# A change to a kernel

A Trainium2 kernel in raw Bass. Each change is traced through the code before it is run; then its result is given, and at the end why.

## The inputs

From the reference program:

~~~python
kernel_name = 'mk_gnn_resnorm_d4_gnn_r32_e0c849'
~~~

The reference program's inputs, by name, type and shape:

~~~text
x: float32 [625, 256]
src: int32 [10625]
dst: int32 [10625]
edge_attr_256: float32 [10625, 256]
edge_attr_32: float32 [10625, 32]
L0_gnn_W_gcn: float32 [256, 256]
L0_gnn_b_gcn: float32 [256]
L0_gnn_Wih_e: float32 [40, 256]
L0_gnn_Whh_e: float32 [40, 10]
L0_gnn_bih_e: float32 [40]
L0_gnn_bhh_e: float32 [40]
L0_gnn_Wih_d: float32 [1024, 10]
L0_gnn_Whh_d: float32 [1024, 256]
L0_gnn_bih_d: float32 [1024]
L0_gnn_bhh_d: float32 [1024]
L1_gnn_W1: float32 [256, 256]
L1_gnn_b1: float32 [256]
L1_gnn_W2: float32 [256, 256]
L1_gnn_b2: float32 [256]
L1_gnn_bn1_gamma: float32 [256]
L1_gnn_bn1_beta: float32 [256]
L1_gnn_bn1_mean: float32 [256]
L1_gnn_bn1_var: float32 [256]
L1_gnn_bn2_gamma: float32 [256]
L1_gnn_bn2_beta: float32 [256]
L1_gnn_bn2_mean: float32 [256]
L1_gnn_bn2_var: float32 [256]
L2_gnn_Wq: float32 [256, 256]
L2_gnn_Wk: float32 [256, 256]
L2_gnn_Wv: float32 [256, 256]
L2_gnn_Wo_w: float32 [256, 256]
L2_gnn_Wo_b: float32 [256]
L2_gnn_ln1_g: float32 [256]
L2_gnn_ln1_b: float32 [256]
L2_gnn_ln2_g: float32 [256]
L2_gnn_ln2_b: float32 [256]
L2_gnn_ffn_w1: float32 [256, 512]
L2_gnn_ffn_b1: float32 [512]
L2_gnn_ffn_w2: float32 [512, 256]
L2_gnn_ffn_b2: float32 [256]
L3_gnn_g1_Wl: float32 [256, 256]
L3_gnn_g1_Wr: float32 [256, 256]
L3_gnn_g1_We: float32 [32, 256]
L3_gnn_g1_att: float32 [8, 32]
L3_gnn_g1_b: float32 [256]
L3_gnn_g2_Wl: float32 [256, 256]
L3_gnn_g2_Wr: float32 [256, 256]
L3_gnn_g2_We: float32 [32, 256]
L3_gnn_g2_att: float32 [8, 32]
L3_gnn_g2_b: float32 [256]
L3_gnn_n1_g: float32 [256]
L3_gnn_n1_b: float32 [256]
L3_gnn_n2_g: float32 [256]
L3_gnn_n2_b: float32 [256]
L3_gnn_n3_g: float32 [256]
L3_gnn_n3_b: float32 [256]
L3_gnn_ff_W1: float32 [256, 1024]
L3_gnn_ff_b1: float32 [1024]
L3_gnn_ff_W2: float32 [1024, 256]
L3_gnn_ff_b2: float32 [256]
~~~

## The kernel

This version passes the check below. Parts that the changes do not touch are left out, as marked.

~~~python
from contextlib import ExitStack
import concourse.bass as bass
from concourse import mybir
F32 = mybir.dt.float32
F16 = mybir.dt.float16
BF16 = mybir.dt.bfloat16
I32 = mybir.dt.int32
ALU = mybir.AluOpType
ACT = mybir.ActivationFunctionType
AX = mybir.AxisListType.X
P = 128
N = 625
Q = 125
NC = N // Q
E = 10625
T = E // Q
F = 256
KF = F // P
EF = 32
HE = 10
# ... lines 21 to 23 left out
U = 5
# ... lines 25 to 30 left out
KS = 106
# ... lines 32 to 37 left out
VEC_AT = {name: sum(VEC_BLOCKS[v] for v in VECS[:i]) for i, name in enumerate(VECS)}
# ... lines 39 to 41 left out
class Phase:
# ... lines 43 to 50 left out
    def sb(self, name, shape, dt=F32):
        return self.ctx.enter_context(self.nc.sbuf_tensor(f"{self.name}_{name}", shape, dt))
    def ps(self, name, shape):
        return self.ctx.enter_context(self.nc.psum_tensor(f"{self.name}_{name}", shape, F32))
    def sem(self, name):
        handle = self.nc.alloc_semaphore(f"{self.name}_{name}")
        Phase.used.append(handle)
        return handle
# ... lines 59 to 65 left out
def vec(mem, name):
    at = VEC_AT[name]
    return mem.vecs[:, at:at + VEC_BLOCKS[name]]
# ... lines 69 to 71 left out
        block = ph.block()
        @block.sync
        def _(sp):
            for to, of in pairs[0::2]:
                sp.dma_start(to, of).then_inc(loaded, 16)
            sp.wait_ge(loaded, 16 * len(pairs))
        @block.scalar
        def _(act):
            for to, of in pairs[1::2]:
                act.dma_start(to, of).then_inc(loaded, 16)
def dense(nc, x, w, out, k_blocks, m_blocks, func, bias=None, scale=1.0):
    with Phase(nc, "dense") as ph:
        product = ph.ps("product", [P, 2, 1024])
        product_ready, evacuated = ph.sem("product_ready"), ph.sem("evacuated")
        block = ph.block()
        @block.tensor
        def _(pe):
            for m in range(m_blocks):
                if m >= 2:
                    pe.wait_ge(evacuated, m - 1)
                for a, b in PIECES:
                    for k in range(k_blocks):
                        last = pe.matmul(product[:, m % 2, a:b], w[:, k, m * P:(m + 1) * P], x[:, k, a:b],
                                         start=(k == 0), stop=(k == k_blocks - 1))
                last.then_inc(product_ready, 1)
        @block.scalar
        def _(act):
            for m in range(m_blocks):
                act.wait_ge(product_ready, m + 1)
                act.activation(out[:, m, 0:N], product[:, m % 2, 0:N], func, scale=scale,
                               bias=0.0 if bias is None else bias[:, m:m + 1]).then_inc(evacuated, 1)
def node_major(nc, x, w, out, cols):
    with Phase(nc, "nodes") as ph:
        product = ph.ps("product", [P, 2, 512])
        product_ready, evacuated = ph.sem("product_ready"), ph.sem("evacuated")
        block = ph.block()
        @block.tensor
        def _(pe):
            for c in range(NC):
                if c >= 2:
                    pe.wait_ge(evacuated, c - 1)
                for k in range(KF):
                    last = pe.matmul(product[0:Q, c % 2, 0:cols], x[:, k, c * Q:(c + 1) * Q], w[:, k, 0:cols],
                                     start=(k == 0), stop=(k == KF - 1))
                last.then_inc(product_ready, 1)
        @block.vector
        def _(dve):
            for c in range(NC):
                dve.wait_ge(product_ready, c + 1)
                dve.tensor_copy(out[:, c, 0:cols], product[0:Q, c % 2, 0:cols]).then_inc(evacuated, 1)
def layer_norm(nc, mem, x, out, gain=None, shift=None):
    with Phase(nc, "ln") as ph:
        mean, var = ph.ps("mean", [P, 1024]), ph.ps("var", [P, 1024])
# ... lines 125 to 128 left out
        block = ph.block()
        @block.tensor
        def _(pe):
            for a, b in PIECES:
                for k in range(KF):
                    last = pe.matmul(mean[:, a:b], mem.averager[:], x[:, k, a:b], start=(k == 0), stop=(k == KF - 1))
            last.then_inc(mean_ready, 1)
            pe.wait_ge(squares_ready, KF)
            for a, b in PIECES:
                for k in range(KF):
                    last = pe.matmul(var[:, a:b], mem.averager[:], squares[:, k, a:b], start=(k == 0), stop=(k == KF - 1))
            last.then_inc(var_ready, 1)
        @block.scalar
        def _(act):
            for k in range(KF):
                act.wait_ge(centred_ready, k + 1)
                act.activation(squares[:, k, :], centred[:, k, :], ACT.Square).then_inc(squares_ready, 1)
            act.wait_ge(var_ready, 1)
            act.activation(rstd[:], var[:, 0:N], ACT.Sqrt, bias=mem.eps[:, 0:1]).then_inc(std_ready, 1)
        @block.vector
        def _(dve):
            dve.wait_ge(mean_ready, 1)
            for k in range(KF):
                dve.tensor_tensor(centred[:, k, :], x[:, k, :], mean[:, 0:N], ALU.subtract).then_inc(centred_ready, 1)
# ... lines 153 to 156 left out
            for k in range(KF):
                dve.tensor_tensor(out[:, k, :], centred[:, k, :], rstd[:], ALU.mult).then_inc(normed, 1)
            if gain is not None:
                for k in range(KF):
                    dve.wait_ge(normed, k + 1)
                    dve.tensor_scalar(out[:, k, :], out[:, k, :], gain[:, k:k + 1], shift[:, k:k + 1], ALU.mult, ALU.add)
def setup(nc, mem, d):
    load(nc, [(mem.src[:], d["src"]), (mem.dst[:], d["dst"]), (mem.averager[:], d["averager"]), (mem.vecs[:], d["vecs"]),
              (mem.x[:], d["x"])])
    with Phase(nc, "count") as ph:
# ... lines 167 to 170 left out
        low = [ph.ps(f"low{c}", [P, 512]) for c in range(NC)]
        high = ph.ps("high", [P, 2, 512])
        REST = N - 512
        iota_ready, node_ready, index_ready = ph.sem("iota_ready"), ph.sem("node_ready"), ph.sem("index_ready")
        hot_ready, counted, zeroed = ph.sem("hot_ready"), ph.sem("counted"), ph.sem("zeroed")
        block = ph.block()
        def rest(c):
            return high[0:Q, c // 4, (c % 4) * REST:(c % 4 + 1) * REST]
        @block.gpsimd
        def _(pool):
            pool.iota(node_i[:], pattern=[[1, N]], base=0, channel_multiplier=0).then_inc(iota_ready, 1)
        @block.vector
        def _(dve):
            dve.memset(mem.eps[:], EPS)
            for c in range(NC):
                dve.memset(low[c][:], 0.0).then_inc(zeroed, 1)
            dve.memset(high[:], 0.0).then_inc(zeroed, 1)
            dve.tensor_copy(src_f[0:Q, :], mem.src[:]).then_inc(index_ready, 1)
            dve.tensor_copy(dst_f[0:Q, :], mem.dst[:]).then_inc(index_ready, 1)
            dve.wait_ge(iota_ready, 1)
            dve.tensor_copy(node[:], node_i[:]).then_inc(node_ready, 1)
            dve.wait_ge(node_ready, 1)
            dve.wait_ge(index_ready, 2)
            with dve.Fori(0, T // U) as i:
                t = i * U
                for u in range(U):
                    dve.wait_ge(counted, t + u + 1)
                    dve.tensor_scalar(src_hot[0:Q, u, :], node[0:Q, :], src_f[0:Q, bass.ds(t + u, 1)], None,
                                      ALU.is_equal)
                    dve.tensor_scalar(mem.dst_hot[:, bass.ds(t * N + u * N, N)], node[0:Q, :],
                                      dst_f[0:Q, bass.ds(t + u, 1)], None, ALU.is_equal).then_inc(hot_ready, 1)
        @block.tensor
        def _(pe):
            pe.sem_inc(counted, U)
            pe.wait_ge(zeroed, NC + 1)
            with pe.Fori(0, T // U) as i:
                t = i * U
                for u in range(U):
                    pe.wait_ge(hot_ready, t + u + 1)
                    for c in range(NC):
                        rows = src_hot[0:Q, u, c * Q:(c + 1) * Q]
                        pe.matmul(low[c][0:Q, :], rows, mem.dst_hot[:, bass.ds(t * N + u * N, 512)],
                                  start=False, stop=False, skip_group_check=True)
                        last = pe.matmul(rest(c), rows, mem.dst_hot[:, bass.ds(t * N + (u * N + 512), REST)],
                                         start=False, stop=False, skip_group_check=True)
                    last.then_inc(counted, 1)
        @block.scalar
        def _(act):
            act.wait_ge(counted, T + U)
            for c in range(NC):
                act.activation(mem.counts[:, c, 0:512], low[c][0:Q, :], ACT.Copy)
                act.activation(mem.counts[:, c, 512:N], rest(c), ACT.Copy)
def edge_sums(nc, mem, d, agg):
    with Phase(nc, "sums") as ph:
        rows = ph.sb("rows", [Q, U, F])
        index = ph.sb("index", [Q, U], I32)
        index_ready, gathers = ph.sem("index_ready"), ph.sem("gathers")
        prev_row, dst_row = ph.sb("prev_row", [P, U * Q], I32), ph.sb("dst_row", [P, U * Q], I32)
        keep = ph.sb("keep", [P, U * Q])
# ... lines 230 to 237 stand in the diff
        REST = N - 512
        slot = (0, 1, 0, 1, 2)
        load(nc, [(next_dst[:], d["dst_next"]), (identity[:], d["identity"][:, 0, 0:P])])
# ... lines 241 to 252 stand in the diff
                sp.wait_ge(keep_used, i + 1)
                for to, of in ((dst_row, d["dst_row"]), (prev_row, d["prev_row"])):
                    sp.dma_start(to[:], of[:, bass.ds(i * (U * Q), U * Q)].partition_broadcast(P)).then_inc(rows_loaded, 16)
        @block.gpsimd
        def _(pool):
            with pool.Fori(0, T // U) as i:
                t = i * U
                for u in range(U):
                    pool.wait_ge(turned_ready, t + u + 1)
                    pool.tensor_copy(index[:, u:u + 1], mem.src[:, bass.ds(t + u, 1)]).then_inc(index_ready, 1)
                    pool.wait_ge(index_ready, t + u + 1)
                    pool.sem_inc(gathers, 1)
                    pool.indirect_dma_start(rows[:, u, :], None, d["x_table"],
                                            bass.IndirectOffsetOnAxis(ap=index[:, u:u + 1], axis=0)
# ... lines 267 to 342 stand in the diff
    with Phase(nc, "gcn") as g:
        w_gcn, w_enc = g.sb("w_gcn", [P, KF, F]), g.sb("w_enc", [P, KF, P])
        b_enc = g.sb("b_enc", [P, 2])
        agg, hid = g.sb("agg", [P, KF, N]), g.sb("hid", [P, KF, N])
        xe = g.sb("xe", [P, N])
        load(nc, [(w_gcn[:], d["w_gcn"]), (w_enc[:], d["w_enc"]), (b_enc[:], d["b_enc"])])
        edge_sums(nc, mem, d, agg)
        dense(nc, agg, w_gcn, hid, KF, KF, ACT.Relu, vec(mem, 'L0_gnn_b_gcn'))
        with Phase(nc, "xe") as ph:
            product = ph.ps("product", [P, 1024])
            product_ready, bias_ready, xe_ready, hi_ready = (ph.sem(n) for n in ("product_ready", "bias_ready", "xe_ready", "hi_ready"))
            cleared = ph.sem("cleared")
            block = ph.block()
            @block.tensor
            def _(pe):
                for a, b in PIECES:
                    for k in range(KF):
                        last = pe.matmul(product[:, a:b], w_enc[:, k, :], hid[:, k, a:b], start=(k == 0), stop=(k == KF - 1))
                last.then_inc(product_ready, 1)
            @block.vector
            def _(dve):
                dve.tensor_tensor(b_enc[:, 0:1], b_enc[:, 0:1], b_enc[:, 1:2], ALU.add).then_inc(bias_ready, 1)
                dve.memset(mem.xe_parts[:], 0.0).then_inc(cleared, 1)
                dve.wait_ge(cleared, 1)
                dve.memset(mem.xe_parts[96:P, 1:, 0:1], H_SCALE).then_inc(cleared, 1)
                dve.wait_ge(product_ready, 1)
                dve.wait_ge(bias_ready, 1)
                dve.tensor_scalar(xe[:], product[:, 0:N], b_enc[:, 0:1], XE_MAX, ALU.add, ALU.min).then_inc(xe_ready, 1)
                dve.wait_ge(xe_ready, 1)
                dve.tensor_scalar(xe[:], xe[:], -XE_MAX, None, ALU.max).then_inc(xe_ready, 1)
                dve.wait_ge(xe_ready, 2)
                dve.wait_ge(cleared, 2)
                rows = slice(64, 64 + 4 * HE)
                dve.tensor_copy(mem.xe_parts[rows, 0:N, 0], xe[rows, :]).then_inc(hi_ready, 1)
                dve.wait_ge(hi_ready, 1)
                dve.tensor_tensor(mem.xe_parts[rows, 0:N, 1], xe[rows, :], mem.xe_parts[rows, 0:N, 0], ALU.subtract)
def lstm_weights(nc, d, rec_parts, in_parts):
    with Phase(nc, "weights") as g:
        w_rec, w_in, w_in2 = g.sb("w_rec", [P, KF, 4 * F]), g.sb("w_in", [P, 12, P]), g.sb("w_in2", [P, 12, P])
        part = g.sb("part", [P, 12, P], F16)
        part2 = g.sb("part2", [P, 12, P], F16)
        rows = g.sb("rows", [P, 2])
        load(nc, [(w_rec[:], d["w_rec"]), (w_in[:], d["w_in"]), (w_in2[:], d["w_in2"]), (rows[:], d["part_rows"])])
        with Phase(nc, "parts") as ph:
            scaled, hi_ready, lo_ready = ph.sem("scaled"), ph.sem("hi_ready"), ph.sem("lo_ready")
            block = ph.block()
            @block.vector
            def _(dve):
                dve.tensor_tensor(w_in[:], w_in[:], w_in2[:], ALU.add).then_inc(scaled, 1)
                dve.wait_ge(scaled, 1)
                for lo, hi, s in ((0, 2, W_SCALE), (2, 3, 2 * W_SCALE), (3, 4, W_SCALE)):
                    dve.tensor_scalar(w_rec[:, :, lo * F:hi * F], w_rec[:, :, lo * F:hi * F], s, None, ALU.mult).then_inc(scaled, 1)
                    dve.tensor_scalar(w_in[:, 3 * lo:3 * hi, :], w_in[:, 3 * lo:3 * hi, :], s, None, ALU.mult).then_inc(scaled, 1)
                dve.wait_ge(scaled, 7)
                dve.tensor_copy(rec_parts[:, :, 0, :], w_rec[:]).then_inc(hi_ready, 1)
                dve.tensor_copy(part[:], w_in[:]).then_inc(hi_ready, 1)
                dve.wait_ge(hi_ready, 2)
                dve.tensor_tensor(rec_parts[:, :, 1, :], w_rec[:], rec_parts[:, :, 0, :], ALU.subtract)
                dve.tensor_tensor(part2[:], w_in[:], part[:], ALU.subtract).then_inc(lo_ready, 1)
                dve.wait_ge(lo_ready, 1)
                dve.tensor_scalar(part2[:], part2[:], rows[:, 1:2], None, ALU.mult).then_inc(lo_ready, 1)
                dve.wait_ge(lo_ready, 2)
                dve.scalar_tensor_tensor(out=in_parts[:].rearrange("p g m -> p (g m)"), in0=part[:].rearrange("p g m -> p (g m)"),
                                         scalar=rows[:, 0:1], in1=part2[:].rearrange("p g m -> p (g m)"),
                                         op0=ALU.mult, op1=ALU.add)
def lstms(nc, mem, d):
    with Phase(nc, "lstm") as ph:
# ... lines 410 to 419 left out
        ps_ifg = ph.ps("ps_ifg", [P, 3, 512])
        ps_o = ph.ps("ps_o", [P, 3, 512])
# ... lines 422 to 429 left out
        bank = (0, 1, 0, 1, 2)
        block = ph.block()
        @block.tensor
        def _(pe):
            pe.wait_ge(cleared, 4)
            with pe.Fori(0, STEPS // U) as i:
                t = i * U
                for u in range(U):
# ... lines 438 to 441 left out
                    for gate in range(4):
                        for j in range(KF):
                            pe.matmul(column(gate, j), w_in[0:KS, 3 * gate + j, :], inputs[0:KS, (u - 1) % U, :],
                                      start=(gate in (0, 3) and j == 0), stop=False, skip_group_check=True)
                    pe.wait_ge(h_ready, t + u + 1)
                    for part_of in (range(3), range(3, 4)):
                        for gate in part_of:
                            for j in range(KF):
                                for k in range(KF):
                                    for part in range(2):
                                        m = gate * F + j * P
                                        pe.matmul(column(gate, j), w_rec[:, k, part, m:m + P], h_parts[:, k, :],
                                                  start=False, stop=False, skip_group_check=True)
# ... lines 455 to 457 left out
                        for gate in part_of:
                            last = pe.matmul(column(gate, 2), w_in[0:KS, 3 * gate + 2, :], inputs[0:KS, u, :],
                                             start=False, stop=False, skip_group_check=True)
                        last.then_inc(ifg_ready if part_of[0] == 0 else o_ready, 1)
        @block.scalar
        def _(act):
            with act.Fori(0, STEPS // U) as i:
                t = i * U
                for u in range(U):
                    act.wait_ge(sums_ready, t + u + 1)
                    act.activation(act_ifg_c[:, 0:9], gates[:], ACT.Tanh, scale=0.5 / G_SCALE).then_inc(ifg_acted, 1)
                    act.wait_ge(o_sums_ready, t + u + 1)
                    act.activation(act_o[:], gates_o[:], ACT.Tanh, scale=0.5 / G_SCALE).then_inc(o_acted, 1)
                    act.wait_ge(cell_ready, t + u + 1)
                    act.activation(tanh_c[:], act_ifg_c[:, 9:12], ACT.Tanh, scale=0.5).then_inc(tanh_c_ready, 1)
        @block.vector
        def _(dve):
# ... lines 475 to 479 left out
            dve.sem_inc(h_ready, 1)
            dve.sem_inc(z_ready, 1)
            dve.sem_inc(xe_filled, U - 1)
            dve.sem_inc(h_kept, U)
            with dve.Fori(0, STEPS // U) as i:
                t = i * U
                for u in range(U):
                    n = t + u + 1
                    dve.wait_ge(ifg_ready, n)
                    dve.tensor_reduce(gates[:], ps_ifg[:, bank[u], 0:18].rearrange("p (g two) -> p g two", two=2), AX,
                                      ALU.add).then_inc(sums_ready, 1)
                    dve.wait_ge(o_ready, n)
                    dve.tensor_reduce(gates_o[:], ps_o[:, bank[u], 0:6].rearrange("p (g two) -> p g two", two=2), AX,
                                      ALU.add).then_inc(o_sums_ready, 1)
                    dve.wait_ge(ifg_acted, n)
                    dve.scalar_tensor_tensor(out=terms[:], in0=act_ifg_c[:, 0:6], scalar=1.0, in1=act_ifg_c[:, 6:12],
                                             op0=ALU.add, op1=ALU.mult).then_inc(terms_ready, 1)
                    dve.wait_ge(terms_ready, n)
                    dve.scalar_tensor_tensor(out=act_ifg_c[:, 9:12], in0=terms[:, 3:6], scalar=0.5, in1=terms[:, 0:3],
                                             op0=ALU.mult, op1=ALU.add).then_inc(cell_ready, 1)
                    dve.wait_ge(o_acted, n)
                    dve.tensor_scalar(o_scaled[:], act_o[:], 1.0, H_SCALE / 2, ALU.add, ALU.mult).then_inc(o_scaled_ready, 1)
# ... lines 502 to 504 left out
                    dve.tensor_tensor(h_parts[:, :, 0], o_scaled[:, 0:2], tanh_c[:, 0:2], ALU.mult).then_inc(h_hi_ready, 1)
                    dve.tensor_tensor(h_ring[:, u, :], o_scaled[:], tanh_c[:], ALU.mult).then_inc(h32_ready, 1)
                    dve.wait_ge(h32_ready, n)
                    dve.wait_ge(h_hi_ready, n)
                    dve.tensor_tensor(h_parts[:, :, 1], h_ring[:, u, 0:2], h_parts[:, :, 0], ALU.subtract).then_inc(h_ready, 1)
# ... lines 510 to 512 left out
                    dve.tensor_tensor(z_lo, h_ring[0:64, u, 2:3], z_hi, ALU.subtract).then_inc(z_ready, 1)
        @block.gpsimd
        def _(pool):
            pool.wait_ge(cleared, 4)
            with pool.Fori(0, STEPS // U) as i:
                t = i * U
                for u in range(U):
                    pool.wait_ge(h32_ready, t + u + 1)
                    pool.wait_ge(xe_filled, t + (u + U - 1))
                    pool.tensor_copy(mem.h_all[:, :, bass.ds(t + u, 1)], h_ring[:, u, 0:2].rearrange("p (k one) -> p k one", one=1)).then_inc(h_kept, 1)
                    pool.wait_ge(o_ready, t + u + 1)
                    pool.wait_ge(h_kept, t + (u + U + 1))
                    pool.tensor_copy(inputs[64:KS, (u - 1) % U, :],
                                     mem.xe_parts[64:KS, bass.ds(t + (u + U - 1), 1), :].rearrange("p one two -> p (one two)")).then_inc(xe_filled, 1)
def residual_scaled(nc, x, y, out, scale, at=0):
    with Phase(nc, "res") as ph:
        block = ph.block()
        @block.vector
        def _(dve):
            for k in range(KF):
                dve.scalar_tensor_tensor(out=out[:, k, :], in0=y[:, k, at:at + N], scalar=scale, in1=x[:, k, :],
                                         op0=ALU.mult, op1=ALU.add)
def add_into(nc, out, x, y):
    with Phase(nc, "add") as ph:
        block = ph.block()
        @block.vector
        def _(dve):
            dve.tensor_tensor(out[:], x[:], y[:], ALU.add)
# ... lines 541 to 543 left out
        block = ph.block()
        @block.sync
        def _(sp):
            sp.dma_start(table.rearrange("(c p) f -> p c f", p=Q), nodes[:]).then_inc(stored, 16)
            sp.wait_ge(stored, 16)
def batch_norm_fixed(nc, mem, x, out, pfx):
    mean, var, gamma, beta = (vec(mem, pfx + n) for n in ("_mean", "_var", "_gamma", "_beta"))
    with Phase(nc, "bn") as ph:
        scale = ph.sb("scale", [P, KF])
        std_ready, scale_ready, scaled = ph.sem("std_ready"), ph.sem("scale_ready"), ph.sem("scaled")
        block = ph.block()
        @block.scalar
        def _(act):
            act.activation(scale[:], var, ACT.Sqrt, bias=mem.eps[:, 0:1]).then_inc(std_ready, 1)
        @block.vector
        def _(dve):
            dve.wait_ge(std_ready, 1)
            dve.reciprocal(scale[:], scale[:]).then_inc(scale_ready, 1)
            dve.wait_ge(scale_ready, 1)
            dve.tensor_tensor(scale[:], scale[:], gamma, ALU.mult).then_inc(scale_ready, 1)
            dve.wait_ge(scale_ready, 2)
            for k in range(KF):
                dve.tensor_scalar(out[:, k, :], x[:, k, :], mean[:, k:k + 1], scale[:, k:k + 1], ALU.subtract,
                                  ALU.mult).then_inc(scaled, 1)
            for k in range(KF):
                dve.wait_ge(scaled, k + 1)
                dve.tensor_scalar(out[:, k, :], out[:, k, :], beta[:, k:k + 1], None, ALU.add)
def gin_messages(nc, mem, d, agg):
    with Phase(nc, "gin") as ph:
        rows, attr = ph.sb("rows", [Q, U, F]), ph.sb("attr", [Q, U, F])
        index = ph.sb("index", [Q, U], I32)
        message, parts = ph.sb("message", [Q, U, F]), ph.sb("parts", [Q, U, 2, F], F16)
        low, high = ph.ps("low", [P, KF, 512]), ph.ps("high", [P, 512])
        REST = N - 512
        zeroed, index_ready, message_ready, hi_ready, parts_ready, added = (ph.sem(n) for n in (
            "zeroed", "index_ready", "message_ready", "hi_ready", "parts_ready", "added"))
        gathers = ph.sem("gathers")
        gathered = [ph.sem(f"gathered{u}") for u in range(U)]
        loaded = [ph.sem(f"loaded{u}") for u in range(U)]
        block = ph.block()
        @block.sync
        def _(sp):
            with sp.Fori(0, T // U) as i:
                t = i * U
                for u in range(U):
                    sp.wait_ge(message_ready, t + u + 1)
                    sp.dma_start(attr[:, u, :], d["edge_attr"][:, bass.ds((t + u) * F, F)]).then_inc(loaded[u], 16)
        @block.gpsimd
        def _(pool):
            with pool.Fori(0, T // U) as i:
                t = i * U
                for u in range(U):
                    pool.wait_ge(message_ready, t + u + 1)
                    pool.tensor_copy(index[:, u:u + 1], mem.src[:, bass.ds(t + u, 1)]).then_inc(index_ready, 1)
                    pool.wait_ge(index_ready, t + u + 1)
                    pool.sem_inc(gathers, 1)
                    pool.indirect_dma_start(rows[:, u, :], None, mem.table,
                                            bass.IndirectOffsetOnAxis(ap=index[:, u:u + 1], axis=0)).then_inc(gathered[u], 16)
        @block.vector
        def _(dve):
            dve.memset(low[:], 0.0).then_inc(zeroed, 1)
            dve.memset(high[:], 0.0).then_inc(zeroed, 1)
            dve.sem_inc(message_ready, U)
            dve.sem_inc(added, U)
            with dve.Fori(0, T // U) as i:
                t = i * U
                for u in range(U):
                    dve.wait_ge(gathered[u], i * 16 + 16)
                    dve.wait_ge(loaded[u], i * 16 + 16)
                    dve.wait_ge(added, t + u + 1)
                    dve.tensor_tensor(message[:, u, :], rows[:, u, :], attr[:, u, :], ALU.add).then_inc(message_ready, 1)
                    dve.wait_ge(hi_ready, t + u + 1)
                    dve.scalar_tensor_tensor(out=parts[:, u, 1, :], in0=message[:, u, :], scalar=0.0, in1=parts[:, u, 0, :],
                                             op0=ALU.max, op1=ALU.subtract).then_inc(parts_ready, 1)
        @block.scalar
        def _(act):
            with act.Fori(0, T // U) as i:
                t = i * U
                for u in range(U):
                    act.wait_ge(message_ready, t + u + (U + 1))
                    act.activation(parts[:, u, 0, :], message[:, u, :], ACT.Relu).then_inc(hi_ready, 1)
            act.wait_ge(added, T + U)
            act.activation(agg[:, :, 0:512], low[:], ACT.Copy)
            act.activation(agg[:, :, 512:N], high[:, 0:KF * REST].rearrange("p (k n) -> p k n", k=KF), ACT.Copy)
        @block.tensor
        def _(pe):
            pe.wait_ge(zeroed, 2)
            with pe.Fori(0, T // U) as i:
                t = i * U
                for u in range(U):
                    pe.wait_ge(parts_ready, t + u + 1)
# ... lines 635 to 642 left out
def layer_gin(nc, mem, d):
    with Phase(nc, "l1") as g:
        identity, w1, w2 = (g.sb(n, [P, KF, F]) for n in ("identity", "w1", "w2"))
# ... lines 646 to 659 left out
def attention(nc, mem, d, q, k_, v, out):
    NEG = -1e30
    with Phase(nc, "att") as g:
# ... lines 663 to 667 left out
        identity = g.sb("identity", [P, P])
        load(nc, [(minus_head[:], d["minus_head"]), (identity[:], d["identity"][:, 0, 0:P])])
        with Phase(nc, "mask") as ph:
            turned = ph.ps("turned", [P, 2, 1024])
            turned_ready, evacuated = ph.sem("turned_ready"), ph.sem("evacuated")
            block = ph.block()
            @block.tensor
            def _(pe):
                for c in range(NC):
                    if c >= 2:
                        pe.wait_ge(evacuated, c - 1)
                    for s in range(NC):
                        at = (512 if s == NC - 1 else 0) + (0 if s == NC - 1 else s * Q)
                        ins = pe.transpose(turned[0:Q, c % 2, at:at + Q], mem.counts[:, s, c * Q:(c + 1) * Q], identity[0:Q, 0:Q])
                    ins.then_inc(turned_ready, 1)
            @block.vector
            def _(dve):
                dve.memset(v_ones[:, :, :, HD:2 * HD], 1.0)
                for c in range(NC):
                    dve.tensor_copy(v_ones[:, c, :, 0:HD], v[:, c, :].rearrange("p (h e) -> p h e", h=HEADS))
                for c in range(NC):
                    dve.wait_ge(turned_ready, c + 1)
                    for a, b, at in ((0, 4 * Q, 0), (4 * Q, N, 512)):
                        ins = dve.tensor_scalar(no_edge[:, c, a:b], turned[0:Q, c % 2, at:at + b - a], 0.0, NEG,
                                                ALU.is_equal, ALU.mult)
                    ins.then_inc(evacuated, 1)
        with Phase(nc, "top") as ph:
            scores = ph.ps("scores", [P, 3, 1024])
            rows = ph.ps("rows", [HEADS, 1024])
# ... lines 697 to 700 left out
            def _(pe):
# ... lines 702 to 713 left out
                for c in range(NC):
                    at = 512 if c == NC - 1 else c * Q
# ... lines 716 to 718 left out
            def _(dve):
                n = 0
                for c in range(NC):
                    for h in range(HEADS):
# ... lines 723 to 725 left out
                        dve.tensor_tensor_reduce(out=scratch[:, n % 2, :], in0=scores[0:Q, n % 3, 0:N], in1=no_edge[:, c, :],
                                                 scale=1.0, scalar=0.0, op0=ALU.add, op1=ALU.max,
# ... lines 728 to 733 left out
        with Phase(nc, "mix") as ph:
            scores = ph.ps("scores", [P, 2, 1024])
            mixed = ph.ps("mixed", [2 * HD, 2, 1024])
            low, weight = ph.sb("low", [Q, 2, N]), ph.sb("weight", [Q, 2, N])
# ... lines 738 to 769 left out
            def _(act):
                for n in range(len(todo)):
                    act.wait_ge(low_ready, n + 1)
                    act.activation(low[:, n % 2, :], low[:, n % 2, :], ACT.Exp).then_inc(exp_ready, 1)
# ... lines 774 to 822 left out
def loop_attributes(nc, mem, d, loop_ea):
    with Phase(nc, "loops") as ph:
        attr = ph.sb("attr", [Q, U, EF])
        parts = ph.sb("parts", [Q, U, 2, 2 * EF], F16)
        total = ph.ps("total", [2 * EF, 1024])
        inverse = ph.sb("inverse", [EF, N])
        zeroed, loaded, attr_used, hi_ready, parts_ready, added, inverse_ready = (ph.sem(n) for n in (
            "zeroed", "loaded", "attr_used", "hi_ready", "parts_ready", "added", "inverse_ready"))
        block = ph.block()
        @block.sync
        def _(sp):
            with sp.Fori(0, T // U) as i:
                sp.wait_ge(attr_used, i + 1)
                sp.dma_start(attr[:], d["small_attr"][:, bass.ds(i * (U * EF), U * EF)].rearrange("p (u f) -> p u f", u=U)
                             ).then_inc(loaded, 16)
# ... lines 838 to 859 left out
        def _(pe):
            pe.wait_ge(zeroed, 3)
            with pe.Fori(0, T // U) as i:
                t = i * U
                pe.wait_ge(parts_ready, i + 1)
                for u in range(U):
                    for part in range(2):
                        for a, b in PIECES:
                            ins = pe.matmul(total[:, a:b], parts[:, u, part, :], mem.dst_hot[:, bass.ds((t + u) * N + a, b - a)],
                                            start=False, stop=False, skip_group_check=True)
                ins.then_inc(added, 1)
# ... lines 871 to 885 left out
        block = ph.block()
        @block.sync
        def _(sp):
            with sp.Fori(0, T // U) as i:
                sp.wait_ge(attr_used, i + 1)
                sp.dma_start(attr[:, 0:U * Q], d["small_attr_t"][:, bass.ds(i * (U * Q), U * Q)]).then_inc(attr_loaded, 16)
# ... lines 892 to 941 left out
def run_maxima(nc, mem, d, scores, top):
    NEG = -1e30
    G = U * Q
    with Phase(nc, "maxima") as ph:
        next_dst, last = ph.sb("next_dst", [Q, T], I32), ph.sb("last", [Q, T])
        dst_row, prev_row = ph.sb("dst_row", [HEADS, G], I32), ph.sb("prev_row", [HEADS, G], I32)
# ... lines 948 to 950 left out
        ends, parts = ph.sb("ends", [Q, U, HEADS]), ph.sb("parts", [Q, U, 72], F16)
        flags = ph.sb("flags", [Q, U, HEADS])
        runs, some = ph.sb("runs", [HEADS, N]), ph.sb("some", [HEADS, N])
        identity = ph.sb("identity", [P, P])
        turned, back, total = ph.ps("turned", [HEADS, 1024]), ph.ps("back", [Q, 512]), ph.ps("total", [72, 1024])
# ... lines 956 to 961 left out
        block = ph.block()
        at = lambda u: 512 if u == U - 1 else u * Q
        @block.sync
        def _(sp):
            with sp.Fori(0, T // U) as i:
                sp.wait_ge(rows_used, i + 1)
                for to, of in ((dst_row, d["dst_row"]), (prev_row, d["prev_row"])):
                    sp.dma_start(to[:], of[:, bass.ds(i * G, G)].partition_broadcast(HEADS)).then_inc(rows_loaded, 16)
        @block.scalar
        def _(act):
            act.sem_inc(turned_ready, 1)
            with act.Fori(0, T // U) as i:
                act.wait_ge(turned_ready, i + 1)
                act.activation(own[:], scores[:, bass.ds(i * (U * HEADS), U * HEADS)], ACT.Copy).then_inc(own_ready, 1)
# ... lines 976 to 1041 left out
def gat_loops(nc, mem, d, pfx, x, w_l, w_r, w_e, loop_ea, top, loop_exp):
    with Phase(nc, "selfs") as ph:
        z = ph.ps("z", [P, 2, 1024])
        loop_score, rows = ph.ps("loop_score", [HEADS, 1024]), ph.ps("rows", [Q, NC, HEADS])
# ... lines 1046 to 1048 left out
        identity = ph.sb("identity", [P, P])
# ... lines 1050 to 1052 left out
        block = ph.block()
# ... lines 1054 to 1073 left out
        def _(act):
            for m in range(KF):
                act.wait_ge(z_ready, m + 1)
                act.activation(z_sb[:, m, :], z[:, m, 0:N], ACT.Copy).then_inc(z_out, 1)
            act.wait_ge(below, 1)
            act.activation(loop_exp[:], loop_exp[:], ACT.Exp)
# ... lines 1080 to 1092 left out
        def _(sp):
            sp.wait_ge(nodes_ready, 1)
            sp.dma_start(mem.table_top.rearrange("(c p) h -> p c h", p=Q), nodes[:]).then_inc(stored, 16)
            sp.wait_ge(stored, 16)
def gat_messages(nc, mem, d, scores, num, den):
    with Phase(nc, "mess") as ph:
        rows, top = ph.sb("rows", [Q, U, F]), ph.sb("top", [Q, U, HEADS])
        s_index, d_index = ph.sb("s_index", [Q, U], I32), ph.sb("d_index", [Q, U], I32)
        below, weight = ph.sb("below", [Q, U, HEADS]), ph.sb("weight", [Q, U, HEADS])
        W = F + HEADS
        message, parts = ph.sb("message", [Q, U, W]), ph.sb("parts", [Q, U, 2, W], F16)
        low, high, low_den = ph.ps("low", [P, KF, 512]), ph.ps("high", [P, 512]), ph.ps("low_den", [HEADS, 512])
        REST = N - 512
        (zeroed, index_ready, below_ready, weight_ready, scaled, message_ready, hi_ready, parts_ready, added) = (ph.sem(n) for n in (
            "zeroed", "index_ready", "below_ready", "weight_ready", "scaled", "message_ready", "hi_ready", "parts_ready", "added"))
# ... lines 1108 to 1110 left out
        block = ph.block()
# ... lines 1112 to 1187 left out
        block = ph.block()
        @block.tensor
        def _(pe):
            for k in range(KF):
                for a, b in PIECES:
                    ins = pe.matmul(wide[:, k, a:b], spread[:, k * P:(k + 1) * P], loop_exp[:, a:b], start=True, stop=True)
            ins.then_inc(wide_ready, 1)
            pe.wait_ge(den_ready, 2)
            for k in range(KF):
                for a, b in PIECES:
                    ins = pe.matmul(inverse[:, k, a:b], spread[:, k * P:(k + 1) * P], den[:, a:b], start=True, stop=True)
            ins.then_inc(inverse_ready, 1)
# ... lines 1200 to 1217 left out
def batch_norm_step(nc, mem, y, gain, shift, x, out):
    with Phase(nc, "bnstep") as ph:
        mean, total, scale = ph.sb("mean", [P, KF]), ph.sb("total", [P, KF]), ph.sb("scale", [P, KF])
        squares = ph.sb("squares", [P, KF, N])
        summed, centred, squared, var_ready, std_ready, chain = (ph.sem(n) for n in (
            "summed", "centred", "squared", "var_ready", "std_ready", "chain"))
        block = ph.block()
        @block.scalar
        def _(act):
            for k in range(KF):
                act.wait_ge(centred, k + 1)
                act.activation(squares[:, k, :], y[:, k, :], ACT.Square).then_inc(squared, 1)
            act.wait_ge(var_ready, 1)
            act.activation(scale[:], total[:], ACT.Sqrt, bias=mem.eps[:, 0:1], scale=1.0 / N).then_inc(std_ready, 1)
# ... lines 1232 to 1293 left out
        mem.xe_parts = g.sb("xe_parts", [P, STEPS + U, 2], F16)
        mem.h_all = g.sb("h_all", [P, KF, STEPS])
# ... lines 1296 to 1302 left out
        mem = Memory()
        mem.src, mem.dst = top.sb("src", [Q, T], I32), top.sb("dst", [Q, T], I32)
        mem.averager, mem.vecs, mem.eps = top.sb("averager", [P, P]), top.sb("vecs", [P, N_VEC]), top.sb("eps", [P, 1])
        mem.dst_hot = top.sb("dst_hot", [Q, T * N], F16)
        mem.counts = top.sb("counts", [Q, NC, N])
        mem.x = top.sb("x", [P, KF, N])
        mem.table, mem.table_r = (nc.dram_tensor(n, (N, F), F32).ap() for n in ("table", "table_r"))
        mem.table_top = nc.dram_tensor("table_top", (N, HEADS), F32).ap()
# ... lines 1311 to 1316 left out
def store(nc, mem, d, out):
    with Phase(nc, "store") as ph:
        nodes = ph.sb("nodes", [Q, NC, F])
        identity = ph.sb("identity", [P, KF, F])
# ... lines 1321 to 1326 left out
            def _(sp):
                sp.dma_start(out.rearrange("(c p) f -> p c f", p=Q), nodes[:]).then_inc(stored, 16)
                sp.wait_ge(stored, 16)
def lay_out(inputs):
# ... lines 1331 to 1367 left out
    rows = np.zeros((P, 2), np.float32)
# ... lines 1369 to 1405 left out
~~~

## The check

Each version is built for the chip and then run in the instruction-level simulator with its race detector on. The run must end, and the outputs must be finite and agree with the reference within bounds. A version can fail by a data race, a semaphore race, a deadlock, NaN or inf, wrong values, a read of memory that it has not written, or a refusal by the build. The simulator fills memory that was never written with NaN and refuses most reads of bytes that still belong to an earlier tile. The race detector takes semaphore waits and drains, with what follows from them, as order. Queue order serves between TensorE's matmuls and transposes, except in the row-tile case below; on another engine it does not order a compute instruction's write after an earlier compute instruction's read, whatever the distance. It also counts as data races, when nothing orders them, two engines on one PSUM bank and 32-partition quadrant, reads included; two matmuls from different row tiles of one tiling mode into one bank and quadrant; and two Pool instructions in which different Q7 cores both read or both write the same 16 partitions, the cores being counted from each operand's start partition. A wait on an engine's compute instruction covers its earlier compute instructions. Most reads of SBUF or PSUM bytes last written under another tensor's name are refused, padding included.

## Change 1, to the kernel above

~~~diff
--- before.py
+++ after.py
@@ -230,8 +230,8 @@
         last = ph.sb("last", [Q, T])
         next_dst = ph.sb("next_dst", [Q, T], I32)
         sums = ph.sb("sums", [P, U, KF, Q])
-        masked, remainder = ph.sb("masked", [Q, 3, F]), ph.sb("remainder", [Q, 3, F])
-        parts = ph.sb("parts", [Q, 3, 3, F], BF16)
+        remainder = ph.sb("remainder", [Q, U, F])
+        parts = ph.sb("parts", [Q, U, 3, F], BF16)
         identity = ph.sb("identity", [P, P])
         turned, back = ph.ps("turned", [P, 2, 512]), ph.ps("back", [P, 2, 512])
         low, high = ph.ps("low", [P, KF, 512]), ph.ps("high", [P, 512])
@@ -241,12 +241,14 @@
         zeroed, last_ready, rows_loaded, keep_ready, keep_used = (ph.sem(n) for n in (
             "zeroed", "last_ready", "rows_loaded", "keep_ready", "keep_used"))
         gathered = [ph.sem(f"gathered{u}") for u in range(U)]
-        turned_ready, summed, back_ready, masked_ready = (ph.sem(n) for n in ("turned_ready", "summed", "back_ready", "masked_ready"))
+        turned_ready, summed, back_ready = (ph.sem(n) for n in ("turned_ready", "summed", "back_ready"))
         hi_ready, rest_ready, mid_ready, parts_ready, added = (ph.sem(n) for n in ("hi_ready", "rest_ready", "mid_ready", "parts_ready", "added"))
         block = ph.block()
         def piece(buf, u, k, width):
             at = (slot[u] % 2) * KF * width + k * width
             return buf[:, slot[u] // 2, at:at + width]
+        def both(u):
+            return back[0:Q, slot[u] // 2, (slot[u] % 2) * F:(slot[u] % 2 + 1) * F]
         @block.sync
         def _(sp):
             with sp.Fori(0, T // U) as i:
@@ -267,76 +269,113 @@
                                             ).then_inc(gathered[u], 16)
         @block.tensor
         def _(pe):
+            def turn(tile, u, i):
+                pe.wait_ge(gathered[u], i * 16 + 16)
+                pe.wait_ge(summed, tile + 1)
+                for k in range(KF):
+                    ins = pe.transpose(piece(turned, u, k, Q), rows[:, u, k * P:(k + 1) * P], identity[0:Q, 0:Q])
+                ins.then_inc(turned_ready, 1)
+            def turn_back(tile, u):
+                pe.wait_ge(summed, tile + 3)
+                pe.wait_ge(rest_ready, tile + 1)
+                for k in range(KF):
+                    ins = pe.transpose(piece(back, u, k, P)[0:Q, :], sums[:, u, k, :], identity[:])
+                ins.then_inc(back_ready, 1)
+            def add(tile, u):
+                pe.wait_ge(parts_ready, tile + 1)
+                for part in range(3):
+                    for k in range(KF):
+                        w = parts[:, u, part, k * P:(k + 1) * P]
+                        pe.matmul(low[:, k, :], w, mem.dst_hot[:, bass.ds(tile * N, 512)],
+                                  start=False, stop=False, skip_group_check=True)
+                        ins = pe.matmul(high[:, k * REST:(k + 1) * REST], w, mem.dst_hot[:, bass.ds(tile * N + 512, REST)],
+                                        start=False, stop=False, skip_group_check=True)
+                ins.then_inc(added, 1)
             pe.sem_inc(turned_ready, U)
             pe.wait_ge(zeroed, 3)
-            with pe.Fori(0, T // U) as i:
-                t = i * U
-                for u in range(U):
-                    pe.wait_ge(gathered[u], i * 16 + 16)
-                    pe.wait_ge(summed, t + u + 1)
-                    for k in range(KF):
-                        ins = pe.transpose(piece(turned, u, k, Q), rows[:, u, k * P:(k + 1) * P], identity[0:Q, 0:Q])
-                    ins.then_inc(turned_ready, 1)
-                    pe.wait_ge(summed, t + u + 3)
-                    pe.wait_ge(masked_ready, t + u + 1)
-                    for k in range(KF):
-                        ins = pe.transpose(piece(back, u, k, P)[0:Q, :], sums[:, u, k, :], identity[:])
-                    ins.then_inc(back_ready, 1)
-                    pe.wait_ge(parts_ready, t + u + 1)
-                    for part in range(3):
-                        for k in range(KF):
-                            w = parts[:, slot[u], part, k * P:(k + 1) * P]
-                            pe.matmul(low[:, k, :], w, mem.dst_hot[:, bass.ds((t + u) * N, 512)],
-                                      start=False, stop=False, skip_group_check=True)
-                            ins = pe.matmul(high[:, k * REST:(k + 1) * REST], w, mem.dst_hot[:, bass.ds((t + u) * N + 512, REST)],
-                                            start=False, stop=False, skip_group_check=True)
-                    ins.then_inc(added, 1)
-        @block.vector
-        def _(dve):
+            for u in range(U):
+                turn(u, u, 0)
+                if u >= 1:
+                    turn_back(u - 1, u - 1)
+                if u >= 3:
+                    add(u - 3, u - 3)
+            with pe.Fori(1, T // U) as i:
+                t = i * U
+                for u in range(U):
+                    turn(t + u, u, i)
+                    turn_back(t + (u - 1), (u - 1) % U)
+                    add(t + (u - 3), (u - 3) % U)
+            turn_back(T - 1, U - 1)
+            for tile in range(T - 3, T):
+                add(tile, tile % U)
+        @block.vector
+        def _(dve):
+            def compare(i):
+                dve.wait_ge(rows_loaded, i * 32 + 32)
+                dve.tensor_tensor(keep[:], dst_row[:], prev_row[:], ALU.is_equal).then_inc(keep_used, 1)
+                dve.wait_ge(keep_used, i + 2)
+            def scan(tile, u):
+                dve.wait_ge(turned_ready, tile + (U + 1))
+                dve.wait_ge(summed, tile + 2)
+                for k in range(KF):
+                    ins = dve.tensor_tensor_scan(sums[:, u, k, :], keep[:, u * Q:(u + 1) * Q], piece(turned, u, k, Q),
+                                                 sums[:, (u - 1) % U, k, Q - 1:Q], ALU.mult, ALU.add)
+                ins.then_inc(summed, 1)
+            def split_rest(tile, u):
+                dve.wait_ge(hi_ready, tile + 1)
+                dve.scalar_tensor_tensor(out=remainder[:, u, :], in0=both(u), scalar=last[:, bass.ds(tile, 1)],
+                                         in1=parts[:, u, 0, :], op0=ALU.mult, op1=ALU.subtract).then_inc(rest_ready, 1)
+            def split_lo(tile, u):
+                dve.wait_ge(mid_ready, tile + 1)
+                dve.tensor_tensor(parts[:, u, 2, :], remainder[:, u, :], parts[:, u, 1, :], ALU.subtract).then_inc(parts_ready, 1)
             dve.memset(low[:], 0.0).then_inc(zeroed, 1)
             dve.memset(high[:], 0.0).then_inc(zeroed, 1)
             dve.memset(sums[:, U - 1, :, :], 0.0).then_inc(zeroed, 1)
             dve.tensor_tensor(last[:], mem.dst[:], next_dst[:], ALU.not_equal).then_inc(last_ready, 1)
             dve.sem_inc(keep_used, 1)
             dve.sem_inc(summed, 2)
-            dve.sem_inc(added, 2)
+            dve.sem_inc(rest_ready, 2)
+            dve.sem_inc(added, U)
             dve.wait_ge(zeroed, 3)
-            with dve.Fori(0, T // U) as i:
-                t = i * U
-                dve.wait_ge(rows_loaded, i * 32 + 32)
-                dve.tensor_tensor(keep[:], dst_row[:], prev_row[:], ALU.is_equal).then_inc(keep_used, 1)
-                dve.wait_ge(keep_used, i + 2)
-                for u in range(U):
-                    n = t + u + 1
-                    dve.wait_ge(turned_ready, t + u + (U + 1))
-                    dve.wait_ge(summed, t + u + 2)
-                    for k in range(KF):
-                        ins = dve.tensor_tensor_scan(sums[:, u, k, :], keep[:, u * Q:(u + 1) * Q], piece(turned, u, k, Q),
-                                                     sums[:, (u - 1) % U, k, Q - 1:Q], ALU.mult, ALU.add)
-                    ins.then_inc(summed, 1)
-                    dve.wait_ge(hi_ready, n)
-                    dve.tensor_tensor(remainder[:, slot[u], :], masked[:, slot[u], :], parts[:, slot[u], 0, :],
-                                      ALU.subtract).then_inc(rest_ready, 1)
-                    dve.wait_ge(mid_ready, n)
-                    dve.tensor_tensor(parts[:, slot[u], 2, :], remainder[:, slot[u], :], parts[:, slot[u], 1, :],
-                                      ALU.subtract).then_inc(parts_ready, 1)
+            dve.wait_ge(last_ready, 1)
+            compare(0)
+            for u in range(U):
+                scan(u, u)
+                if u >= 1:
+                    split_rest(u - 1, u - 1)
+                if u >= 2:
+                    split_lo(u - 2, u - 2)
+            with dve.Fori(1, T // U) as i:
+                t = i * U
+                compare(i)
+                for u in range(U):
+                    scan(t + u, u)
+                    split_rest(t + (u - 1), (u - 1) % U)
+                    split_lo(t + (u - 2), (u - 2) % U)
+            split_rest(T - 1, U - 1)
+            split_lo(T - 2, U - 2)
+            split_lo(T - 1, U - 1)
         @block.scalar
         def _(act):
+            def split_hi(tile, u):
+                act.wait_ge(back_ready, tile + 1)
+                act.wait_ge(added, tile + 1)
+                act.activation(parts[:, u, 0, :], both(u), ACT.Copy, scale=last[:, bass.ds(tile, 1)]).then_inc(hi_ready, 1)
+            def split_mid(tile, u):
+                act.wait_ge(rest_ready, tile + 3)
+                act.activation(parts[:, u, 1, :], remainder[:, u, :], ACT.Copy).then_inc(mid_ready, 1)
             act.wait_ge(last_ready, 1)
-            act.sem_inc(masked_ready, 2)
-            with act.Fori(0, T // U) as i:
-                t = i * U
-                for u in range(U):
-                    n = t + u + 1
-                    act.wait_ge(back_ready, n)
-                    act.wait_ge(added, n)
-                    both = back[0:Q, slot[u] // 2, (slot[u] % 2) * F:(slot[u] % 2 + 1) * F]
-                    act.activation(masked[:, slot[u], :], both, ACT.Copy, scale=last[:, bass.ds(t + u, 1)]).then_inc(masked_ready, 1)
-                    act.wait_ge(masked_ready, t + u + 3)
-                    act.activation(parts[:, slot[u], 0, :], masked[:, slot[u], :], ACT.Copy).then_inc(hi_ready, 1)
-                    act.wait_ge(rest_ready, n)
-                    act.activation(parts[:, slot[u], 1, :], remainder[:, slot[u], :], ACT.Copy).then_inc(mid_ready, 1)
-            act.wait_ge(added, T + 2)
+            for u in range(U):
+                split_hi(u, u)
+                if u >= 1:
+                    split_mid(u - 1, u - 1)
+            with act.Fori(1, T // U) as i:
+                t = i * U
+                for u in range(U):
+                    split_hi(t + u, u)
+                    split_mid(t + (u - 1), (u - 1) % U)
+            split_mid(T - 1, U - 1)
+            act.wait_ge(added, T + U)
             act.activation(agg[:, :, 0:512], low[:], ACT.Copy)
             act.activation(agg[:, :, 512:N], high[:, 0:KF * REST].rearrange("p (k n) -> p k n", k=KF), ACT.Copy)
 def gcn_input(nc, mem, d):
~~~

### Trace

1. Hunks in order.
   - Buffers: `masked` goes. `remainder` goes from 3 to `U` = 5 slots, and `parts` from 3 to 5 slots. `turned` and `back` stay `[P, 2, 512]`, two PSUM banks each.
   - Semaphores and helpers: `masked_ready` goes. `both(u)` names a [125, 256] piece of `back` by `slot[u]`.
   - TensorE: helpers `turn`, `turn_back`, `add`, with skews 0, 1 and 3. Trip 0 is peeled, `Fori(1, 17)` follows, then a tail.
   - VectorE: helpers `compare`, `scan`, `split_rest`, `split_lo`, skews 0, 1 and 2. Presets are `keep_used` 1, `summed` 2, `rest_ready` 2, `added` 5.
   - ScalarE: `split_hi` reads `back` directly with `scale=last`; `split_mid` has skew 1. The final wait is `added` >= 90.

2. Space and operands. `masked` frees 3072 bytes per partition, `remainder` grows by 2048 and `parts` goes from 4608 to 7680, a net +2048. The total cannot be formed from the visible lines, and the growth is small. `split_rest` takes one PSUM tensor (`both(u)`), an SBUF bf16 tensor and an SBUF [P, 1] scalar. That keeps within the limit of one PSUM tensor input for VectorE.

3. Tile coverage. The prologue does turn 0..4, back 0..3 and add 0..1. The loop at i=1, u=0 does turn(5), back(4), add(2); at i=16, u=4 it does turn(84), back(83), add(81). The tail does back(84), add 82..84. Every tile appears once. The adds total 85, so with the preset `added` ends at 90 = T + U, which matches ScalarE's last wait.

4. Is there a deadlock? Take tile 10.
   - TensorE issues turn(10), back(9), add(7).
   - add(7) needs `parts_ready` 8, which is lo(7), issued by VectorE after scan(9) and rest(8). rest(8) needs hi(8), which needs back(8), earlier on the TensorE queue.
   - lo(7) also needs mid(7), which ScalarE issues after hi(8).
   - hi(10) needs `added` >= 11, so with the preset of 5 it needs add 0..5, already behind.

   Each need points to earlier work, so no cycle appears.

5. Buffer reuse in SBUF.
   - `parts[:, u, 0]` for tile 5 is written after `added` >= 6, so after add(0).
   - `remainder[:, 0]` for tile 5 is written after `hi_ready` >= 6. That wait covers mid(0) on ScalarE and, through add(0) and `parts_ready`, lo(0).
   - `sums[:, 0]` for tile 5 is rewritten after `turned_ready` >= 11, turn(5), which follows back(0) on TensorE.
   - `rows[:, 0]` for gather 5 waits `turned_ready` >= 6, so turn(0).

   These four are closed.

6. `turned`: with `slot = (0, 1, 0, 1, 2)` and index `slot[u] // 2`, tiles u = 0..3 all use bank 0 and u = 4 uses bank 1. Slot 0 takes columns 0..249, slot 1 takes 256-free packing at `KF * Q` = 250..499. Disjoint columns, one bank.

7. Can turn(1) write bank 0 while scan(0) reads it?
   - turn(1) executes `pe.wait_ge(gathered[1], 16)` and `pe.wait_ge(summed, 2)`. The line `dve.sem_inc(summed, 2)` meets the second before any scan.
   - The gather of tile 1 waits `turned_ready` >= 2, met by `pe.sem_inc(turned_ready, U)`. Its index copy waits on nothing of VectorE's scan.
   - scan(0) waits `turned_ready` >= 6, turn(0), then reads `piece(turned, 0, k, Q)` on all 128 partitions.
   - Between turn(0) and turn(1) on TensorE stands nothing: at u = 0 neither `turn_back` nor `add` is called.

   So a TensorE write and a VectorE read of one bank in all four quadrants are unordered. The removed code had `turn_back` of the same tile, with `wait_ge(summed, t + u + 3)`, before the next turn; that wait made scan(0) finish first. The Trainium skill's PSUM page states that two engines on one bank and quadrant collide even at disjoint columns.

8. Does the steady state close it? Before turn(7), TensorE has passed back(5) with `summed` >= 8, and turn(7) itself asks for `summed` >= 8, meaning scans 0..5. scan(6), with slot 1, reads bank 0; turn(7), u = 2, slot 0, writes bank 0. It stays open on most tiles.

9. `back` has the same layout. back(1) waits `summed` >= 4 and `rest_ready` >= 2, the latter met by the preset. Its other queue predecessor, turn(2), waits only on scans. hi(0) on ScalarE and rest(0) on VectorE read bank 0, columns 0..255, while back(1) writes columns 256..511 of it. Nothing orders them. In addition, hi(1) on ScalarE waits `back_ready` 2 and `added` 2 (preset 5), so its read of bank 0 is unordered with rest(0)'s read on VectorE.

10. `keep`: compare(1) rewrites it after scan(4) read `keep[:, 500:625]`.
    - VectorE's waits between them are `hi_ready` >= 4, `mid_ready` >= 3 and `rows_loaded` >= 64.
    - hi(3) follows back(3), which needs `summed` >= 6, only scan(3). The row loads wait `keep_used` >= 2, which compare(0) gives.
    - scan(4)'s increment is first awaited by VectorE in scan(5), after compare(1).

    This is a write after a read on VectorE with queue order only, another unordered pair. The old body waited `hi_ready` for the same tile, which covered the scan through TensorE.

11. Weighing: no deadlock, space or operand fault is visible, and the arithmetic still forms high, middle and low parts from the masked sum. The first unordered pair met is turn(1) against scan(0) on `turned` bank 0. The `back` and `keep` pairs follow. The missing order is in the semaphores themselves, not in timing, so the forecast is that the race detector reports a data race.

Verdict before the run: it fails with a data race (chance of passing: 4 in 100).

### Result

The version failed with a data race.

~~~text
PsumBankConflict: PSUM bank conflict (core 0): DVE READ(sums380_turned) and the earlier PE WRITE(sums380_turned) both use PSUM bank 0, partitions 0-31, and nothing orders them: the earlier instruction is PE instruction #854 and engine DVE is only synchronized with PE instructions through #852.
Prior Instruction I-509 :  PE Matmult out=[dt.float32@sums380_turned_set+375:[[1024, 128], [1, 125]]] in=[dt.float32@sums380_identity_set:[[128, 125], [1, 125]], dt.float32@sums380_rows_set+384:[[1280, 125], [1, 128]]] start_tensor_calc=True stop_tensor_calc=True is_transpose=True tile_size=(128, 128) tile_position=(0, 0)  update:S[sums380_turned_ready]++1
Current Instruction I-820 : DVE TensorScalarPtr wait:S[sums380_summed]>=2 out=[dt.float32@sums380_sums_set:[[1250, 128], [1, 125]]] in=[dt.float32@sums380_keep_set:[[625, 128], [1, 125]], dt.float32@sums380_sums_set+1124:[[1250, 128], [1, 1]], dt.float32@sums380_turned_set:[[1024, 128], [1, 125]]] op0=AluOpType.mult reverse0=False op1=AluOpType.add reverse1=False apply_transpose=False is_tensor_scalar_addr=False is_scalar_tensor_tensor=True is_tensor_tensor_scan=True negate_second_output=False 
~~~

## Trying a fix

Step 7 names it: the Matmult I-509 is turn(1), k = 1 (column 375), and I-820 is scan(0), ordered only through PE #852, not #854. Turns need scan(n-1), backs rest(n-1); `compare` needs the previous trip's last scan, which mends steps 8 to 10.

~~~diff
--- before.py
+++ after.py
@@ -272,5 +272,5 @@
             def turn(tile, u, i):
                 pe.wait_ge(gathered[u], i * 16 + 16)
-                pe.wait_ge(summed, tile + 1)
+                pe.wait_ge(summed, tile + 2)
                 for k in range(KF):
                     ins = pe.transpose(piece(turned, u, k, Q), rows[:, u, k * P:(k + 1) * P], identity[0:Q, 0:Q])
@@ -278,5 +278,5 @@
             def turn_back(tile, u):
                 pe.wait_ge(summed, tile + 3)
-                pe.wait_ge(rest_ready, tile + 1)
+                pe.wait_ge(rest_ready, tile + 2)
                 for k in range(KF):
                     ins = pe.transpose(piece(back, u, k, P)[0:Q, :], sums[:, u, k, :], identity[:])
@@ -313,4 +313,5 @@
             def compare(i):
                 dve.wait_ge(rows_loaded, i * 32 + 32)
+                dve.wait_ge(summed, i * U + 2)
                 dve.tensor_tensor(keep[:], dst_row[:], prev_row[:], ALU.is_equal).then_inc(keep_used, 1)
                 dve.wait_ge(keep_used, i + 2)
~~~

With presets of 2, the counts mean scan(n-1) before turn(n), rest(n-1) before back(n), hence before hi(n), and scan(5i-1) before compare(i). Each wait looks back: scan(n-1) needs turn(n-1), and rest(n-1) needs back(n-1), both earlier on TensorE, so no cycle shows. Skews, buffers and final counts stay. The remaining risk is a further pair hidden behind the first report; the printed buffers show none. Chance of passing: 91 in 100.

The patched version passed the check.

The run confirms the three waits together. It proves no hunk alone, nor behaviour on a chip, where the patched version was not run. The patch cures the fault but over-orders: the cause's "Turns need scan(n-1), backs rest(n-1)" is too wide, since u = 4 uses the other bank from its neighbours u = 3 and the next u = 0. Given up without need, at u = 4 and at the next u = 0, is the overlap of a turn with the previous scan, and of a back with the previous rest; at u = 1 to 3 that overlap was the fault itself.

## Why change 1 failed

The deciding rule is in the stated check and the Trainium skill's PSUM page: a write by one engine and a read by another on one bank and quadrant need an order, even at disjoint columns. The packing is older than the change; the old body's `pe.wait_ge(summed, t + u + 3)`, ahead of the next turn, had made it safe for `turned`. A run on a chip can go wrong too: that page measures `PSUM_COLLISION` and mostly wrong read data when such accesses overlap.

The trace in hindsight. Step 7 decided it and holds. Step 9's "waits only on scans" leaves out that `turn(2)` also waits for `gathered[2]`, but that wait orders nothing against `hi(0)` or `rest(0)`.

The first result settles only the pair of step 7. The doubts of steps 9 and 10 hold in the code, but no run reported them. The patched version has neither: back(1) now asks for `rest_ready` >= 3, so rest(0) is done, and `dve.wait_ge(summed, i * U + 2)` asks for 7 at i = 1, so scan(4) has finished with `keep`.

To carry over. When a loop over tiles is skewed so that one engine's next write no longer follows the wait that belonged to the current tile, list which neighbouring tiles share a PSUM bank and 32-partition quadrant. Check that an order from waits that a preset does not already meet separates each access there from the other engine's, reads against reads and disjoint columns included.
